# A change to a kernel

A Trainium2 kernel in raw Bass. Each change is traced through the code before it is run; then its result is given, and at the end why.

## The inputs

From the reference program:

~~~python
kernel_name = 'mk_dlrm_tower_d1_rec_r8_537a46'
~~~

The reference program's inputs, by name, type and shape:

~~~text
dense_ctx: float32 [2048, 16]
ids: int32 [2048, 32]
tbl_0: float32 [1250, 256]
tbl_1: float32 [1250, 256]
tbl_2: float32 [1250, 256]
tbl_3: float32 [12500, 256]
tbl_4: float32 [12500, 256]
tbl_5: float32 [1250, 256]
tbl_6: float32 [1000, 256]
tbl_7: float32 [1000, 256]
tbl_8: float32 [12500, 256]
tbl_9: float32 [12500, 256]
tbl_10: float32 [1000, 256]
tbl_11: float32 [12500, 256]
tbl_12: float32 [12500, 256]
tbl_13: float32 [1250, 256]
tbl_14: float32 [12500, 256]
tbl_15: float32 [12500, 256]
tbl_16: float32 [1250, 256]
tbl_17: float32 [1250, 256]
tbl_18: float32 [1000, 256]
tbl_19: float32 [1000, 256]
tbl_20: float32 [1250, 256]
tbl_21: float32 [1250, 256]
tbl_22: float32 [1000, 256]
tbl_23: float32 [1000, 256]
tbl_24: float32 [1250, 256]
tbl_25: float32 [1000, 256]
tbl_26: float32 [1250, 256]
tbl_27: float32 [1000, 256]
tbl_28: float32 [1000, 256]
tbl_29: float32 [1000, 256]
tbl_30: float32 [1000, 256]
tbl_31: float32 [1250, 256]
W_top1: float32 [512, 512]
b_top1: float32 [512]
W_top2: float32 [512, 256]
b_top2: float32 [256]
W_top3: float32 [256, 1]
~~~

## The kernel

This version passes the check below.

~~~python
from contextlib import ExitStack
import concourse.bass as bass
import numpy as np
from concourse import mybir
F32 = mybir.dt.float32
BF16 = mybir.dt.bfloat16
I32 = mybir.dt.int32
ALU = mybir.AluOpType
ACT = mybir.ActivationFunctionType
P = 128
SQ = 32
FG = 4
HOT = 2
HOTS = (2, 1)
HOTS_FIRST = (0, 2)
HOTS_LAST = (2, 0)
PARTS = 3
RING = 3
def slot_order(table_rows):
    by_size = sorted(range(len(table_rows)), key=lambda f: (table_rows[f], -f))
    hot = sorted(by_size[:HOT])
    return hot + [f for f in range(len(table_rows)) if f not in hot]
def pick_order(fields, n_dense):
    n = len(fields)
    half = n // 2
    def row(slot_a, slot_b):
        a, b = sorted((fields[slot_a], fields[slot_b]))
        return a * (n - 1) - a * (a - 1) // 2 + b - a - 1
    order = []
    for j in range(n - 1):
        for k in range(1, half + 1):
            order.append(row(j, j + k) if j + k < n else row(j + k - n, j + 1))
    return order + [n * (n - 1) // 2 + d for d in range(n_dense)]
def schedule(first, last):
    if first:
        order = "t0 t1 t2 d0 t3 t4 d1 t5 t6 d2 t7 d3"
    elif last:
        order = "t0 t1 t2 t3 d0 t4 t5 d1 t6 d2 t7 d3"
    else:
        order = "t0 t1 t2 t3 d0 t4 t5 d1 t6 t7 d2 d3"
    return [({"t": "turn", "d": "dots"}[x[0]], int(x[1:])) for x in order.split()]
def hots(first, last, u):
    return (HOTS_FIRST if first else HOTS_LAST if last else HOTS)[u]
def hots_of(tile, n_tiles):
    return hots(tile < 2, tile >= n_tiles - 2, tile % 2)
def lay_out_ids(ids, fields):
    n_samples, n = ids.shape
    n_tiles = n_samples // P
    out = np.zeros((P, n_tiles, n + HOT), np.int32)
    for t in range(n_tiles):
        hot = hots_of(t, n_tiles)
        of_tile = ids[t * P:(t + 1) * P][:, fields]
        out[:, t, :n - hot] = of_tile[:, hot:].reshape(n - hot, P).T
        out[:, t, n:] = of_tile[:, :HOT]
    return out
def first_rows(n_tiles, table_rows, fields):
    n = len(fields)
    begin = np.concatenate([[0], np.cumsum(table_rows)])
    out = np.zeros((P, n_tiles, n), np.int32)
    for t in range(n_tiles):
        hot = hots_of(t, n_tiles)
        out[:, t, :n - hot] = np.tile(begin[fields[hot:]], P).reshape(n - hot, P).T
    return out
def dlrm_tower(nc, dense, ids, starts, table, table_rows, fields, w1, b1, w2, b2, w3, out):
    TILES, N = starts.shape[1:]
    B = TILES * P
    D = table.shape[1]
    ND = dense.shape[1]
    F1, H1 = w1.shape
    H2 = w2.shape[1]
    STEPS = TILES // 2
    DC = D // P
    NG = N // FG
    Q = P // SQ
    HALF = N // 2
    FC = F1 // P
    C1 = H1 // P
    C2 = H2 // P
    BLOCKS = 4
    BG = SQ // BLOCKS
    USES = NG + BLOCKS
    V = table_rows[fields[0]]
    VC = -(-V // P)
    VP = V // VC
    assert USES % RING == 0 and HOT < FG and VP * VC == V
    assert all(table_rows[f] == V for f in fields[:HOT])
    assert N == SQ and DC == 2 and ND == HALF and F1 == N * HALF and TILES % 2 == 0
    with ExitStack() as ctx:
        def sb(name, shape, dt=F32):
            return ctx.enter_context(nc.sbuf_tensor(name, shape, dt))
        def psum(name, shape):
            return ctx.enter_context(nc.psum_tensor(name, shape, F32))
        def sem(name):
            return ctx.enter_context(nc.semaphore(name))
        ids_all = sb("ids_all", [P, TILES, N + HOT], I32)
        starts_sb = sb("starts_sb", [P, TILES, N], I32)
        rows_all = sb("rows_all", [P, TILES, N], I32)
        rows_now = sb("rows_now", [P, 2, N], I32)
        rows = [sb(f"rows{u}", [P, N - min(HOTS_FIRST[u], HOTS[u], HOTS_LAST[u]), D]) for u in range(2)]
        turned = sb("turned", [P, DC, P, N])
        blocks = sb("blocks", [P, SQ, N])
        squares = sb("squares", [P, N * N])
        picked = sb("picked", [P, 2, F1])
        feats = sb("feats", [P, FC, P])
        hid1 = sb("hid1", [P, C1, P])
        hid2 = sb("hid2", [P, C2, P])
        y_row = sb("y_row", [1, B])
        w1_sb = sb("w1_sb", [P, FC, H1])
        w2_sb = sb("w2_sb", [P, C1, H2])
        w3_sb = sb("w3_sb", [P, C2])
        b1_sb = sb("b1_sb", [P, C1])
        b2_sb = sb("b2_sb", [P, C2])
        ident = sb("ident", [P, P])
        hot_rest = sb("hot_rest", [VP, HOT, VC, D])
        hot_part = sb("hot_part", [VP, PARTS, HOT, VC, D], BF16)
        hot_ids = sb("hot_ids", [P, HOT])
        one_hot = sb("one_hot", [VP, 2, VC, HOT, P], BF16)
        row_int = sb("row_int", [VP, VC], I32)
        row_no = sb("row_no", [VP, VC])
        ring_ps = [psum(f"ring_ps{k}", [P, 2, FG, P]) for k in range(RING)]
        feat_ps = psum("feat_ps", [P, FC, P])
        hid1_ps = feat_ps
        hid2_ps = psum("hid2_ps", [P, FC, P])
        y_ps = hid2_ps[0:1, C2, :]
        ids_ps = hid2_ps[0:VP, 0:HOT, :]
        ids_landed = [sem("first_ids_landed"), sem("ids_landed")]
        rows_known = sem("rows_known")
        rows_now_set = sem("rows_now_set")
        weights_landed = sem("weights_landed")
        ident_zero = sem("ident_zero")
        ident_ready = sem("ident_ready")
        rows_landed = [[sem(f"rows_landed{u}_{g}") for g in range(NG)] for u in range(2)]
        ring_ready = sem("ring_ready")
        ring_moved = [sem("ring_moved_dve"), sem("ring_moved_act")]
        tables_landed = [sem(f"tables_landed{h}") for h in range(HOT)]
        row_ints_made = sem("row_ints_made")
        row_nos_made = sem("row_nos_made")
        parts_made_act = sem("parts_made_act")
        parts_made_dve = sem("parts_made_dve")
        hot_ids_made = sem("hot_ids_made")
        ids_turned = sem("ids_turned")
        one_hot_made = sem("one_hot_made")
        squared = sem("squared")
        pairs_picked = sem("pairs_picked")
        dense_landed = [sem(f"dense_landed{u}") for u in range(2)]
        feat_ready = sem("feat_ready")
        feat_moved = sem("feat_moved")
        hid1_ready = sem("hid1_ready")
        hid1_moved = sem("hid1_moved")
        hid2_ready = sem("hid2_ready")
        hid2_moved = sem("hid2_moved")
        y_ready = sem("y_ready")
        y_moved = sem("y_moved")
        y_stored = sem("y_stored")
        flat = squares[:]
        pairs = bass.AP(flat.tensor, flat.offset + 1, [list(flat.ap[0]), [N + 1, N - 1], [1, HALF]])
        block = ctx.enter_context(nc.Block())
        def hots_next(last, u):
            return not last if u == 1 else hots(False, last, 1) > 0
        def gathers(w, hot):
            return range(max(w * FG - hot, 0), (w + 1) * FG - hot)
        def place_of(order, kind, n):
            return order.index((kind, n))
        def samples_done(b, hot):
            end = (b + 1) * BG * Q * (N - hot)
            return [w for w in range(NG) if w == 0 or gathers(w, hot)[0] * P < end]
        def steps(eng, body):
            body(0, True, False)
            with eng.Fori(1, STEPS - 1) as i:
                body(i, False, False)
            body(STEPS - 1, False, True)
        N_WEIGHTS = 5
        SPLIT_USES = (1, 4, 6, 7)
        IDS_USE = 8
        first_row = [sum(table_rows[:f]) for f in fields[:HOT]]
        @block.sync
        def _(sp):
            for tiles in (slice(0, 2), slice(2, TILES)):
                sp.dma_start(ids_all[:, tiles, :], ids[:, tiles, :]).then_inc(ids_landed[tiles.start // 2], 16)
                sp.dma_start(starts_sb[:, tiles, :], starts[:, tiles, :]).then_inc(ids_landed[tiles.start // 2], 16)
            for h in range(HOT):
                sp.wait_ge(rows_landed[0][h], 16 * FG)
                sp.dma_start(hot_rest[:, h, :, :], table[first_row[h]:first_row[h] + V, :].rearrange("(p c) d -> p c d", c=VC)).then_inc(tables_landed[h], 16)
            sp.wait_ge(rows_landed[0][4], 16 * FG)
            sp.dma_start(w1_sb[:], w1.rearrange("(c p) n -> p c n", p=P)).then_inc(weights_landed, 16)
            sp.dma_start(w2_sb[:], w2.rearrange("(c p) n -> p c n", p=P)).then_inc(weights_landed, 16)
            with nc.allow_non_contiguous_dma(reason="a bias column for each partition, a few hundred elements"):
                sp.dma_start(b1_sb[:], b1.rearrange("(c p) -> p c", p=P)).then_inc(weights_landed, 16)
                sp.dma_start(b2_sb[:], b2.rearrange("(c p) -> p c", p=P)).then_inc(weights_landed, 16)
                sp.dma_start(w3_sb[:], w3.rearrange("(c p) a -> p (c a)", p=P)).then_inc(weights_landed, 16)
            def body(i, first, last):
                for u in range(2):
                    if not first:
                        sp.wait_ge(feat_ready, i * 2 + (u - 1))
                    sp.dma_start(picked[:, u, F1 - ND:], dense[bass.ds(i * (2 * P) + u * P, P), :]).then_inc(dense_landed[u], 16)
            steps(sp, body)
            sp.wait_ge(y_moved, TILES)
            sp.dma_start(out.rearrange("b a -> a b"), y_row[:]).then_inc(y_stored, 16)
            sp.wait_ge(y_stored, 16)
        @block.gpsimd
        def _(pool):
            pool.memset(ident[:], 0.0).then_inc(ident_zero, 1)
            pool.wait_ge(ident_zero, 1)
            pool.affine_select(out=ident[:], in_=ident[:], compare_op=ALU.not_equal, fill=1.0, base=0,
                               pattern=[[-1, P]], channel_multiplier=1).then_inc(ident_ready, 1)
            pool.iota(row_int[:], [[1, VC]], base=0, channel_multiplier=VC).then_inc(row_ints_made, 1)
            def body(i, first, last):
                known = [i * 2 + (u + 1) for u in range(2)]
                turned_count = [i * (4 * USES) + (u - 2) * (2 * USES) + 2 * USES for u in range(2)]
                if not first:
                    known = [pool.snap(x) for x in known]
                    turned_count = [pool.snap(x) for x in turned_count]
                    for count in known + turned_count:
                        pool.compute_val(count)
                for u in range(2):
                    pool.wait_ge(ids_landed[0], 32)
                    pool.wait_ge(rows_now_set, known[u])
                    if not first:
                        pool.wait_ge(ring_ready, turned_count[u])
                    for kind, w in schedule(first and u == 0, last and u == 1):
                        if kind == "turn":
                            for k in gathers(w, hots(first, last, u)):
                                pool.indirect_dma_start(
                                    rows[u][:, k, :], None, table,
                                    bass.IndirectOffsetOnAxis(ap=rows_now[:, u, k:k + 1], axis=0),
                                ).then_inc(rows_landed[u][w], 16)
            steps(pool, body)
        @block.tensor
        def _(pe):
            def ring_free(i, u, first, use):
                if not (first and u == 0 and use < RING):
                    for moved in ring_moved:
                        pe.wait_ge(moved, i * (2 * USES) + (u * USES + use + 1 - RING))
            def look_up(u, hot, bank, c):
                for h in range(hot):
                    for v in range(VC):
                        for part in range(PARTS):
                            pe.matmul(bank[:, h, :], hot_part[:, part, h, v, c * P:(c + 1) * P],
                                      one_hot[:, u, v, h, :], start=(v == 0 and part == 0),
                                      stop=(v == VC - 1 and part == PARTS - 1))
            def turn(i, u, first, last, use, w):
                ring_free(i, u, first, use)
                bank = [ring_ps[use % RING][:, c, :, :] for c in range(DC)]
                hot = hots(first, last, u)
                if w == 0 and hot:
                    if first:
                        pe.wait_ge(parts_made_act, 2 * HOT)
                        pe.wait_ge(parts_made_dve, 2 * HOT)
                    pe.wait_ge(one_hot_made, i * 2 + u)
                    for c in range(DC):
                        look_up(u, hot, bank[c], c)
                n = len(gathers(w, hot))
                if first:
                    before = 0
                else:
                    n_first, n_inner = (len(gathers(w, hot[u])) for hot in (HOTS_FIRST, HOTS))
                    before = i * (16 * n_inner) + 16 * (n_first - n_inner)
                pe.wait_ge(rows_landed[u][w], before + 16 * n)
                for c in range(DC):
                    for k in gathers(w, hot):
                        turned_row = pe.transpose(bank[c][:, (k + hot) % FG, :], rows[u][:, k, c * P:(c + 1) * P], ident[:])
                    turned_row.then_inc(ring_ready, 1)
            def dot(i, u, hot, order, use, b):
                turned_by = max(place_of(order, "turn", w) for w in samples_done(b, hot)) + 1
                for moved in ring_moved:
                    pe.wait_ge(moved, i * (2 * USES) + (u * USES + max(turned_by, use + 1 - RING)))
                for g in range(BG):
                    product = ring_ps[use % RING][:, g // FG, g % FG, :]
                    s = (b * BG + g) * Q
                    for c in range(DC):
                        x = turned[:, c, s:s + Q, :].rearrange("p q f -> p (q f)")
                        last = pe.matmul(product, x, x, start=(c == 0), stop=(c == DC - 1))
                    if g % FG == FG - 1:
                        last.then_inc(ring_ready, 1)
            def turn_ids(n, first_tile):
                pe.wait_ge(hot_ids_made, n)
                if not first_tile:
                    pe.wait_ge(y_moved, n - 1)
                for h in range(HOT):
                    last = pe.transpose(ids_ps[:, h, :], hot_ids[:, h:h + 1].to_broadcast([P, VP]), ident[:])
                last.then_inc(ids_turned, 1)
            def feature(n, v, landed, first_tile):
                pe.wait_ge(pairs_picked, n + 1)
                pe.wait_ge(dense_landed[v], landed)
                if not first_tile:
                    pe.wait_ge(hid1_moved, n * C1)
                for c in range(FC):
                    last = pe.transpose(feat_ps[:, c, :], picked[:, v, c * P:(c + 1) * P], ident[:])
                last.then_inc(feat_ready, 1)
            def layer1(n, first_tile):
                if first_tile:
                    pe.wait_ge(weights_landed, 16 * N_WEIGHTS)
                pe.wait_ge(feat_moved, n + 1)
                for m in range(C1):
                    for c in range(FC):
                        last = pe.matmul(hid1_ps[:, m, :], w1_sb[:, c, m * P:(m + 1) * P], feats[:, c, :],
                                         start=(c == 0), stop=(c == FC - 1))
                last.then_inc(hid1_ready, 1)
            def layer2(n, ids_next=True):
                pe.wait_ge(hid1_moved, n * C1 + C1)
                if ids_next:
                    pe.wait_ge(one_hot_made, n + 1)
                else:
                    pe.wait_ge(y_moved, n)
                for m in range(C2):
                    for c in range(C1):
                        last = pe.matmul(hid2_ps[:, m, :], w2_sb[:, c, m * P:(m + 1) * P], hid1[:, c, :],
                                         start=(c == 0), stop=(c == C1 - 1))
                last.then_inc(hid2_ready, 1)
            def layer3(n):
                pe.wait_ge(hid2_moved, n * C2 + C2)
                for c in range(C2):
                    last = pe.matmul(y_ps, w3_sb[:, c:c + 1], hid2[:, c, :], start=(c == 0), stop=(c == C2 - 1))
                last.then_inc(y_ready, 1)
            pe.wait_ge(ident_ready, 1)
            def body(i, first, last):
                for u in range(2):
                    before = i * 2 + (u - 1)
                    mlp = not (first and u == 0)
                    first_mlp = first and u == 1
                    order = schedule(first and u == 0, last and u == 1)
                    for use, (kind, k) in enumerate(order):
                        if kind == "turn":
                            turn(i, u, first, last, use, k)
                        else:
                            dot(i, u, hots(first, last, u), order, use, k)
                        if mlp and use == 0:
                            feature(before, 1 - u, i * 16 + u * 16, first_mlp)
                        if mlp and use == 2:
                            layer1(before, first_mlp)
                        if mlp and use == 4:
                            layer2(before, ids_next=hots(first, last, u) > 0)
                        if mlp and use == 6:
                            layer3(before)
                        if use == IDS_USE and hots_next(last, u):
                            turn_ids(before + 2, first and u == 0)
            steps(pe, body)
            feature(TILES - 1, 1, STEPS * 16, False)
            layer1(TILES - 1, False)
            layer2(TILES - 1, ids_next=False)
            layer3(TILES - 1)
        def move_turned(eng, copy, c, i, u, hot, use, w):
            eng.wait_ge(ring_ready, i * (4 * USES) + (u * 2 * USES + 2 * use + 1 + c))
            bank = ring_ps[use % RING][:, c, :, :].rearrange("p f s -> p (f s)")
            cold = N - hot
            if w == 0 and hot:
                copy(turned[:, c, :, 0:hot], bank[:, 0:hot * P].rearrange("p (f s) -> p s f", s=P))
            at, end = gathers(w, hot)[0] * P, (gathers(w, hot)[-1] + 1) * P
            shift = (w * FG - hot) * P
            while at < end:
                s, f = divmod(at, cold)
                whole = (end - at) // cold if f == 0 else 0
                if whole:
                    to = at + whole * cold
                    last = copy(turned[:, c, s:s + whole, hot:N],
                                bank[:, at - shift:to - shift].rearrange("p (s f) -> p s f", f=cold))
                else:
                    to = min(end, at + cold - f)
                    last = copy(turned[:, c, s, hot + f:hot + f + to - at], bank[:, at - shift:to - shift])
                at = to
            last.then_inc(ring_moved[c], 1)
        def move_dots(eng, copy, moved, quarters, i, u, use, b):
            eng.wait_ge(ring_ready, i * (4 * USES) + (u * 2 * USES + 2 * use + 2))
            for q in quarters:
                part = slice(q * SQ, (q + 1) * SQ)
                last = copy(blocks[part, b * BG:(b + 1) * BG, :],
                            ring_ps[use % RING][part, :, :, q * N:(q + 1) * N].rearrange("p a g f -> p (a g) f"))
            last.then_inc(moved, 1)
        @block.vector
        def _(dve):
            def move_y(n):
                dve.wait_ge(y_ready, n + 1)
                dve.tensor_copy(y_row[:, bass.ds(n * P, P)].rearrange("a (g q) -> a q g", q=Q),
                                y_ps.rearrange("a (q g) -> a q g", q=Q)).then_inc(y_moved, 1)
            def find_ids(n):
                if not isinstance(n, int) or n > 1:
                    dve.wait_ge(ids_turned, n - 1)
                dve.tensor_copy(hot_ids[:],
                                ids_all[:, bass.ds(n, 1), N:].rearrange("p a f -> p (a f)")).then_inc(hot_ids_made, 1)
            def set_rows(n, slot):
                dve.tensor_copy(rows_now[:, slot, :], rows_all[:, bass.ds(n, 1), :].rearrange("p a f -> p (a f)")).then_inc(rows_now_set, 1)
            def make_one_hot(n, slot):
                dve.wait_ge(ids_turned, n)
                for v in range(VC):
                    last = dve.tensor_scalar(one_hot[:, slot, v, :, :], ids_ps[:], row_no[:, v:v + 1], None, ALU.is_equal)
                last.then_inc(one_hot_made, 1)
            def split(k):
                part, h = divmod(k, HOT)
                dve.wait_ge(parts_made_act, k + 1)
                dve.tensor_tensor((hot_rest[:, h], hot_part[:, 2, h])[part], hot_rest[:, h], hot_part[:, part, h],
                                  ALU.subtract).then_inc(parts_made_dve, 1)
            for tiles in (slice(0, 2), slice(2, TILES)):
                dve.wait_ge(ids_landed[tiles.start // 2], 32)
                dve.tensor_tensor(rows_all[:, tiles, :], ids_all[:, tiles, 0:N], starts_sb[:, tiles, :],
                                  ALU.add).then_inc(rows_known, 1)
                if tiles.start == 0:
                    dve.wait_ge(rows_known, 1)
                    for slot in range(2):
                        set_rows(slot, slot)
            dve.wait_ge(rows_known, 2)
            dve.wait_ge(row_ints_made, 1)
            dve.tensor_copy(row_no[:], row_int[:]).then_inc(row_nos_made, 1)
            dve.wait_ge(row_nos_made, 1)
            def body(i, first, last):
                for u in range(2):
                    n = i * 2 + u
                    if hots_next(last, u):
                        find_ids(n + 1)
                    for use, (kind, k) in enumerate(schedule(first and u == 0, last and u == 1)):
                        if kind == "turn":
                            move_turned(dve, dve.tensor_copy, 0, i, u, hots(first, last, u), use, k)
                            if k == NG - 1 and not last:
                                set_rows(n + 2, u)
                        else:
                            move_dots(dve, dve.tensor_copy, ring_moved[0], range(0, Q // 2), i, u, use, k)
                        if first and u == 0 and use in SPLIT_USES:
                            split(SPLIT_USES.index(use))
                        if use == 6 and not (first and u == 0):
                            move_y(i * 2 + (u - 1))
                        if use == IDS_USE and hots_next(last, u):
                            make_one_hot(n + 1, 1 - u)
                    for moved in ring_moved:
                        dve.wait_ge(moved, i * (2 * USES) + (u + 1) * USES)
                    dve.transpose(squares[:].rearrange("p (j i) -> p j i", j=N),
                                  blocks[:].rearrange("p s j -> p j s")).then_inc(squared, 1)
                    dve.wait_ge(squared, i * 2 + (u + 1))
                    if not first:
                        dve.wait_ge(feat_ready, i * 2 + (u - 1))
                    dve.tensor_copy(picked[:, u, 0:F1 - ND].rearrange("p (j k) -> p j k", k=HALF),
                                    pairs).then_inc(pairs_picked, 1)
            steps(dve, body)
            move_y(TILES - 1)
        @block.scalar
        def _(act):
            def move_feature(n):
                act.wait_ge(feat_ready, n + 1)
                act.copy(feats[:], feat_ps[:]).then_inc(feat_moved, 1)
            def relu1(n):
                act.wait_ge(hid1_ready, n + 1)
                for m in range(C1):
                    act.activation(hid1[:, m, :], hid1_ps[:, m, :], ACT.Relu, bias=b1_sb[:, m:m + 1]).then_inc(hid1_moved, 1)
            def relu2(n):
                act.wait_ge(hid2_ready, n + 1)
                for m in range(C2):
                    act.activation(hid2[:, m, :], hid2_ps[:, m, :], ACT.Relu, bias=b2_sb[:, m:m + 1]).then_inc(hid2_moved, 1)
            def split(k):
                part, h = divmod(k, HOT)
                if part == 0:
                    act.wait_ge(tables_landed[h], 16)
                else:
                    act.wait_ge(parts_made_dve, h + 1)
                act.copy(hot_part[:, part, h], hot_rest[:, h]).then_inc(parts_made_act, 1)
            def body(i, first, last):
                for u in range(2):
                    before = i * 2 + (u - 1)
                    mlp = not (first and u == 0)
                    for use, (kind, k) in enumerate(schedule(first and u == 0, last and u == 1)):
                        if kind == "turn":
                            move_turned(act, act.copy, 1, i, u, hots(first, last, u), use, k)
                        else:
                            if k == 0 and mlp:
                                act.wait_ge(squared, before + 1)
                            move_dots(act, act.copy, ring_moved[1], range(Q // 2, Q), i, u, use, k)
                        if first and u == 0 and use in SPLIT_USES:
                            split(SPLIT_USES.index(use))
                        if mlp and use == 0:
                            move_feature(before)
                        if mlp and use == 2:
                            relu1(before)
                        if mlp and use == 4:
                            relu2(before)
            steps(act, body)
            move_feature(TILES - 1)
            relu1(TILES - 1)
            relu2(TILES - 1)
def kernel(**inputs):
    import numpy as _np
    import concourse.bacc as _bacc
    from concourse import mybir as _mybir
    from concourse.bass_utils import run_bass_kernel_spmd as _run
    nc = _bacc.Bacc("TRN2", target_bir_lowering=False, num_devices=1)
    n_tables = sum(name.startswith("tbl_") for name in inputs)
    laid = {name: _np.ascontiguousarray(a) for name, a in inputs.items()}
    tables = [laid.pop(f"tbl_{f}") for f in range(n_tables)]
    table_rows = [a.shape[0] for a in tables]
    fields = slot_order(table_rows)
    laid["table"] = _np.concatenate(tables, axis=0)
    laid["ids"] = _np.ascontiguousarray(lay_out_ids(laid["ids"], fields))
    laid["starts"] = _np.ascontiguousarray(first_rows(laid["ids"].shape[1], table_rows, fields))
    n_samples, n_dense = laid["dense_ctx"].shape
    laid["dense_ctx"] = _np.ascontiguousarray(
        laid["dense_ctx"].reshape(n_samples // P, SQ, P // SQ, n_dense).transpose(0, 2, 1, 3).reshape(n_samples, n_dense))
    laid["W_top1"] = _np.ascontiguousarray(laid["W_top1"][pick_order(fields, n_dense)])
    arrays = {f"in_{name}": a for name, a in laid.items()}
    arg = {
        name: nc.dram_tensor(f"in_{name}", a.shape, _mybir.dt.from_np(a.dtype), kind="ExternalInput").ap()
        for name, a in laid.items()
    }
    out = nc.dram_tensor("out_0", (n_samples, 1), _mybir.dt.float32, kind="ExternalOutput").ap()
    dlrm_tower(nc, arg["dense_ctx"], arg["ids"], arg["starts"], arg["table"], table_rows, fields,
               arg["W_top1"], arg["b_top1"], arg["W_top2"], arg["b_top2"], arg["W_top3"], out)
    r = _run(nc, [arrays], core_ids=[0])
    return r.results[0]["out_0"]
~~~

## The check

Each version is built for the chip and then run in the instruction-level simulator with its race detector on. The run must end, and the outputs must be finite and agree with the reference within bounds. A version can fail by a data race, a semaphore race, a deadlock, NaN or inf, wrong values, a read of memory that it has not written, or a refusal by the build. The simulator fills memory that was never written with NaN and refuses most reads of bytes that still belong to an earlier tile. The race detector takes semaphore waits and drains, with what follows from them, as order. Queue order serves between TensorE's matmuls and transposes, except in the row-tile case below; on another engine it does not order a compute instruction's write after an earlier compute instruction's read, whatever the distance. It also counts as data races, when nothing orders them, two engines on one PSUM bank and 32-partition quadrant, reads included; two matmuls from different row tiles of one tiling mode into one bank and quadrant; and two Pool instructions in which different Q7 cores both read or both write the same 16 partitions, the cores being counted from each operand's start partition. A wait on an engine's compute instruction covers its earlier compute instructions. Most reads of SBUF or PSUM bytes last written under another tensor's name are refused, padding included.

## Change 1, to the kernel above

~~~diff
--- before.py
+++ after.py
@@ -35,7 +35,7 @@
     if first:
         order = "t0 t1 t2 d0 t3 t4 d1 t5 t6 d2 t7 d3"
     elif last:
-        order = "t0 t1 t2 t3 d0 t4 t5 d1 t6 d2 t7 d3"
+        order = "t0 t1 t2 d0 t3 t4 d1 t5 d2 t6 t7 d3"
     else:
         order = "t0 t1 t2 t3 d0 t4 t5 d1 t6 t7 d2 d3"
     return [({"t": "turn", "d": "dots"}[x[0]], int(x[1:])) for x in order.split()]
@@ -141,7 +141,7 @@
         ids_turned = sem("ids_turned")
         one_hot_made = sem("one_hot_made")
         squared = sem("squared")
-        pairs_picked = sem("pairs_picked")
+        pairs_picked = [sem("pairs_picked_act"), sem("pairs_picked_dve")]
         dense_landed = [sem(f"dense_landed{u}") for u in range(2)]
         feat_ready = sem("feat_ready")
         feat_moved = sem("feat_moved")
@@ -152,8 +152,11 @@
         y_ready = sem("y_ready")
         y_moved = sem("y_moved")
         y_stored = sem("y_stored")
-        flat = squares[:]
-        pairs = bass.AP(flat.tensor, flat.offset + 1, [list(flat.ap[0]), [N + 1, N - 1], [1, HALF]])
+        def pick(copy, u, half):
+            j, end = ((0, HALF - 1), (HALF - 1, N - 1))[half]
+            flat = squares[:]
+            pairs = bass.AP(flat.tensor, flat.offset + (N + 1) * j + 1, [list(flat.ap[0]), [N + 1, end - j], [1, HALF]])
+            return copy(picked[:, u, j * HALF:end * HALF].rearrange("p (j k) -> p j k", k=HALF), pairs)
         block = ctx.enter_context(nc.Block())
         def hots_next(last, u):
             return not last if u == 1 else hots(False, last, 1) > 0
@@ -161,8 +164,8 @@
             return range(max(w * FG - hot, 0), (w + 1) * FG - hot)
         def place_of(order, kind, n):
             return order.index((kind, n))
-        def samples_done(b, hot):
-            end = (b + 1) * BG * Q * (N - hot)
+        def samples_done(products, hot):
+            end = products * Q * (N - hot)
             return [w for w in range(NG) if w == 0 or gathers(w, hot)[0] * P < end]
         def steps(eng, body):
             body(0, True, False)
@@ -171,6 +174,8 @@
             body(STEPS - 1, False, True)
         N_WEIGHTS = 5
         SPLIT_USES = (1, 4, 6, 7)
+        MLP_USES = {"feature": 0, "layer1": 2, "layer2": 4, "layer3": 6}
+        MLP_USES_LAST = {"feature": 1, "layer1": 3, "layer2": 5, "layer3": 7}
         IDS_USE = 8
         first_row = [sum(table_rows[:f]) for f in fields[:HOT]]
         @block.sync
@@ -261,10 +266,15 @@
                         turned_row = pe.transpose(bank[c][:, (k + hot) % FG, :], rows[u][:, k, c * P:(c + 1) * P], ident[:])
                     turned_row.then_inc(ring_ready, 1)
             def dot(i, u, hot, order, use, b):
-                turned_by = max(place_of(order, "turn", w) for w in samples_done(b, hot)) + 1
-                for moved in ring_moved:
-                    pe.wait_ge(moved, i * (2 * USES) + (u * USES + max(turned_by, use + 1 - RING)))
+                waited = 0
                 for g in range(BG):
+                    if g % FG == 0:
+                        turned_by = max(place_of(order, "turn", w) for w in samples_done(b * BG + g + FG, hot)) + 1
+                        count = max(turned_by, use + 1 - RING)
+                        if count > waited:
+                            for moved in ring_moved:
+                                pe.wait_ge(moved, i * (2 * USES) + (u * USES + count))
+                        waited = count
                     product = ring_ps[use % RING][:, g // FG, g % FG, :]
                     s = (b * BG + g) * Q
                     for c in range(DC):
@@ -280,17 +290,18 @@
                     last = pe.transpose(ids_ps[:, h, :], hot_ids[:, h:h + 1].to_broadcast([P, VP]), ident[:])
                 last.then_inc(ids_turned, 1)
             def feature(n, v, landed, first_tile):
-                pe.wait_ge(pairs_picked, n + 1)
+                for half in pairs_picked:
+                    pe.wait_ge(half, n + 1)
                 pe.wait_ge(dense_landed[v], landed)
                 if not first_tile:
                     pe.wait_ge(hid1_moved, n * C1)
                 for c in range(FC):
                     last = pe.transpose(feat_ps[:, c, :], picked[:, v, c * P:(c + 1) * P], ident[:])
                 last.then_inc(feat_ready, 1)
-            def layer1(n, first_tile):
+            def layer1(n, first_tile, moves=1):
                 if first_tile:
                     pe.wait_ge(weights_landed, 16 * N_WEIGHTS)
-                pe.wait_ge(feat_moved, n + 1)
+                pe.wait_ge(feat_moved, n + moves)
                 for m in range(C1):
                     for c in range(FC):
                         last = pe.matmul(hid1_ps[:, m, :], w1_sb[:, c, m * P:(m + 1) * P], feats[:, c, :],
@@ -315,6 +326,7 @@
             pe.wait_ge(ident_ready, 1)
             def body(i, first, last):
                 for u in range(2):
+                    after = MLP_USES_LAST if last and u == 1 else MLP_USES
                     before = i * 2 + (u - 1)
                     mlp = not (first and u == 0)
                     first_mlp = first and u == 1
@@ -324,19 +336,19 @@
                             turn(i, u, first, last, use, k)
                         else:
                             dot(i, u, hots(first, last, u), order, use, k)
-                        if mlp and use == 0:
+                        if mlp and use == after["feature"]:
                             feature(before, 1 - u, i * 16 + u * 16, first_mlp)
-                        if mlp and use == 2:
+                        if mlp and use == after["layer1"]:
                             layer1(before, first_mlp)
-                        if mlp and use == 4:
+                        if mlp and use == after["layer2"]:
                             layer2(before, ids_next=hots(first, last, u) > 0)
-                        if mlp and use == 6:
+                        if mlp and use == after["layer3"]:
                             layer3(before)
                         if use == IDS_USE and hots_next(last, u):
                             turn_ids(before + 2, first and u == 0)
             steps(pe, body)
             feature(TILES - 1, 1, STEPS * 16, False)
-            layer1(TILES - 1, False)
+            layer1(TILES - 1, False, moves=2)
             layer2(TILES - 1, ids_next=False)
             layer3(TILES - 1)
         def move_turned(eng, copy, c, i, u, hot, use, w):
@@ -366,6 +378,9 @@
                 last = copy(blocks[part, b * BG:(b + 1) * BG, :],
                             ring_ps[use % RING][part, :, :, q * N:(q + 1) * N].rearrange("p a g f -> p (a g) f"))
             last.then_inc(moved, 1)
+        def move_feature(copy, wait_ge, n, chunks):
+            wait_ge(feat_ready, n + 1)
+            copy(feats[:, chunks, :], feat_ps[:, chunks, :]).then_inc(feat_moved, 1)
         @block.vector
         def _(dve):
             def move_y(n):
@@ -404,6 +419,7 @@
             def body(i, first, last):
                 for u in range(2):
                     n = i * 2 + u
+                    after = MLP_USES_LAST if last and u == 1 else MLP_USES
                     if hots_next(last, u):
                         find_ids(n + 1)
                     for use, (kind, k) in enumerate(schedule(first and u == 0, last and u == 1)):
@@ -415,33 +431,39 @@
                             move_dots(dve, dve.tensor_copy, ring_moved[0], range(0, Q // 2), i, u, use, k)
                         if first and u == 0 and use in SPLIT_USES:
                             split(SPLIT_USES.index(use))
-                        if use == 6 and not (first and u == 0):
+                        if use == after["layer3"] and not (first and u == 0):
                             move_y(i * 2 + (u - 1))
                         if use == IDS_USE and hots_next(last, u):
                             make_one_hot(n + 1, 1 - u)
                     for moved in ring_moved:
                         dve.wait_ge(moved, i * (2 * USES) + (u + 1) * USES)
-                    dve.transpose(squares[:].rearrange("p (j i) -> p j i", j=N),
-                                  blocks[:].rearrange("p s j -> p j s")).then_inc(squared, 1)
-                    dve.wait_ge(squared, i * 2 + (u + 1))
+                    if not (first and u == 0):
+                        dve.wait_ge(pairs_picked[0], i * 2 + u)
+                    for rows_j in (slice(0, HALF), slice(HALF, N)):
+                        dve.transpose(squares[:, rows_j.start * N:rows_j.stop * N].rearrange("p (j i) -> p j i", i=N),
+                                      blocks[:, :, rows_j].rearrange("p s j -> p j s")).then_inc(squared, 1)
+                    dve.wait_ge(squared, i * 4 + (2 * u + 2))
                     if not first:
                         dve.wait_ge(feat_ready, i * 2 + (u - 1))
-                    dve.tensor_copy(picked[:, u, 0:F1 - ND].rearrange("p (j k) -> p j k", k=HALF),
-                                    pairs).then_inc(pairs_picked, 1)
+                    pick(dve.tensor_copy, u, 1).then_inc(pairs_picked[1], 1)
             steps(dve, body)
+            move_feature(dve.tensor_copy, dve.wait_ge, TILES - 1, slice(FC // 2, FC))
+            dve.wait_ge(hid1_ready, TILES)
+            for m in range(C1 // 2, C1):
+                dve.tensor_scalar(hid1[:, m, :], hid1_ps[:, m, :], b1_sb[:, m:m + 1], 0.0, ALU.add, ALU.max).then_inc(hid1_moved, 1)
+            dve.wait_ge(hid2_ready, TILES)
+            for m in range(C2 // 2, C2):
+                dve.tensor_scalar(hid2[:, m, :], hid2_ps[:, m, :], b2_sb[:, m:m + 1], 0.0, ALU.add, ALU.max).then_inc(hid2_moved, 1)
             move_y(TILES - 1)
         @block.scalar
         def _(act):
-            def move_feature(n):
-                act.wait_ge(feat_ready, n + 1)
-                act.copy(feats[:], feat_ps[:]).then_inc(feat_moved, 1)
-            def relu1(n):
+            def relu1(n, chunks=C1):
                 act.wait_ge(hid1_ready, n + 1)
-                for m in range(C1):
+                for m in range(chunks):
                     act.activation(hid1[:, m, :], hid1_ps[:, m, :], ACT.Relu, bias=b1_sb[:, m:m + 1]).then_inc(hid1_moved, 1)
-            def relu2(n):
+            def relu2(n, chunks=C2):
                 act.wait_ge(hid2_ready, n + 1)
-                for m in range(C2):
+                for m in range(chunks):
                     act.activation(hid2[:, m, :], hid2_ps[:, m, :], ACT.Relu, bias=b2_sb[:, m:m + 1]).then_inc(hid2_moved, 1)
             def split(k):
                 part, h = divmod(k, HOT)
@@ -452,6 +474,7 @@
                 act.copy(hot_part[:, part, h], hot_rest[:, h]).then_inc(parts_made_act, 1)
             def body(i, first, last):
                 for u in range(2):
+                    after = MLP_USES_LAST if last and u == 1 else MLP_USES
                     before = i * 2 + (u - 1)
                     mlp = not (first and u == 0)
                     for use, (kind, k) in enumerate(schedule(first and u == 0, last and u == 1)):
@@ -459,20 +482,24 @@
                             move_turned(act, act.copy, 1, i, u, hots(first, last, u), use, k)
                         else:
                             if k == 0 and mlp:
-                                act.wait_ge(squared, before + 1)
+                                act.wait_ge(squared, i * 4 + 2 * u)
                             move_dots(act, act.copy, ring_moved[1], range(Q // 2, Q), i, u, use, k)
                         if first and u == 0 and use in SPLIT_USES:
                             split(SPLIT_USES.index(use))
-                        if mlp and use == 0:
-                            move_feature(before)
-                        if mlp and use == 2:
+                        if mlp and use == after["feature"]:
+                            move_feature(act.copy, act.wait_ge, before, slice(0, FC))
+                        if mlp and use == after["layer1"]:
                             relu1(before)
-                        if mlp and use == 4:
+                        if mlp and use == after["layer2"]:
                             relu2(before)
+                    act.wait_ge(squared, i * 4 + (2 * u + 1))
+                    if not first:
+                        act.wait_ge(feat_ready, i * 2 + (u - 1))
+                    pick(act.copy, u, 0).then_inc(pairs_picked[0], 1)
             steps(act, body)
-            move_feature(TILES - 1)
-            relu1(TILES - 1)
-            relu2(TILES - 1)
+            move_feature(act.copy, act.wait_ge, TILES - 1, slice(0, FC // 2))
+            relu1(TILES - 1, C1 // 2)
+            relu2(TILES - 1, C2 // 2)
 def kernel(**inputs):
     import numpy as _np
     import concourse.bacc as _bacc
~~~

### Trace

1. The hunks, in order.
- `schedule`: the last tile's order becomes t0 t1 t2 d0 t3 t4 d1 t5 d2 t6 t7 d3.
- `pairs_picked`: two semaphores, one for ACT and one for DVE.
- `pick`: splits the pair copy at j = 15, `squares` to `picked`.
- `samples_done`: counted in products.
- `MLP_USES_LAST`: uses 1, 3, 5, 7 for the last tile.
- `dot`: waits per group of FG products.
- `feature`: waits on both halves.
- `layer1`: takes `moves`.
- PE body: uses `after`.
- `move_feature`: shared, by chunks of `feat_ps`.
- DVE body: two transposes, each incrementing `squared`, and a wait on `pairs_picked[0]`.
- DVE tail: moves chunks of `feat_ps`, `hid1_ps` and `hid2_ps`.
- ACT: `relu1` and `relu2` take chunk counts, a pick is added per tile, and the tail does half.

2. Shapes. The asserts give N = 32, HALF = 16, F1 = 512, so FC = 4, BG = 8, Q = 4, NG = 8, USES = 12. `feat_ps` is [128, 4, 128] fp32, which is 2048 bytes per partition, one whole bank. `ring_ps` holds 3 tensors of 2 banks. With `feat_ps` and `hid2_ps` that makes 8 banks.

3. Does the new last order place each turn before its dots? Hot is 0 there, so cold = 32 and group w covers 512 units. d0, first half: end = 4·4·32 = 512, so w = 0 only. Second half: 1024, so w = 0, 1. d1 with 16 products: 2048, so w up to 3, and t3 sits at place 4, before d1 at 6. d2 with 24 products: 3072, so w up to 5, and t5 at place 7 precedes d2 at 8. d3 needs t7 at place 10 and sits at 11. All precede.

4. Is the first half of a dot under-waited in a middle tile? With hot = 2, four products give end = 480. `gathers(1, 2)[0]` is 2, or 256, so w = 1 is included; w = 2 starts at 768 and lies beyond sample 16. Hot fields come with w = 0, which is always listed. The ring part, `use + 1 - RING`, is inside `count` at g = 0, so the bank is free before the first product. The g = 4 wait is skipped only where its count is no larger. `samples_done` covers what is read.

5. The transposes. The first writes `squares` columns 0:512 from j 0..15, the second 512:1024. Each j is one 32-wide block, so splitting by j keeps block boundaries. ACT's pick reads 33·j + 1 + k for j 0..14, k 0..15, at most 462 + 1 + 15 = 478, inside the first half. Its wait `squared >= i*4 + (2*u + 1)` is met by the first transpose of tile n = 2i+u. DVE's half begins at 496 and waits for both. `picked` columns are 0:240 and 240:496, disjoint from each other and from the dense DMA at 496:512.

6. Can the next tile's transposes overwrite `squares` under a pick? ACT's reads close with `dve.wait_ge(pairs_picked[0], i * 2 + u)`: for tile 1 it asks 1, for tile 2 it asks 2. DVE's own read is ordered through `feature`, which waits on both halves, and DVE's later `y_ready` wait in `move_y`, which precedes the transposes in every tile after the first, the last one included at use 7. `picked[:, u]` against the older `feature` read is guarded on both engines by `feat_ready >= 2i + u - 1`. `blocks` is guarded on ACT by `squared >= i*4 + 2*u`, which counts both transposes of all earlier tiles.

7. Could ACT and DVE lock up? DVE's transposes wait for ACT's `ring_moved`, posted before ACT reaches its pick. ACT's pick waits for `squared`, which DVE posts before its own pick. DVE's `pairs_picked[0]` wait is for the earlier tile. In the last tile, PE's feature comes after use 1, ACT moves after use 1, `layer1` is at 3, `layer2` at 5 and `layer3` at 7, with ring needs three uses back. Its `layer2` asks `y_moved >= TILES - 2`, supplied by u = 0's `move_y`. No cycle appears.

8. Tail semaphores. Before the tail `feat_moved` stands at TILES-1. `layer1(..., moves=2)` asks TILES - 1 + 2 = TILES + 1, so both halves must have arrived. `layer2` asks TILES·C1, every increment of both engines, and `layer3` asks for all of C2. No subset satisfies a wait, and DVE's tail increments start only after `feat_ready` reaches TILES, past the earlier waits. No semaphore race shows here.

9. Are the tail's operands legal? DVE reads one PSUM tensor with a [P, 1] SBUF scalar and an immediate, and writes SBUF; ADD then MAX with 0.0 is relu with bias. `b1_sb` is ordered through `weights_landed` on PE and `hid1_ready`.

10. Do the two engines meet in a PSUM bank in the tail? ACT runs `move_feature(act.copy, act.wait_ge, TILES - 1, slice(0, FC // 2))` and reads `feat_ps[:, 0:2, :]`. DVE runs the same with `slice(FC // 2, FC)` and reads `feat_ps[:, 2:4, :]`. Each has one wait, `wait_ge(feat_ready, n + 1)`, on the same PE increment. Both reads span all 128 partitions, bytes 0:1024 and 1024:2048 of the one 2 KiB bank from step 2.

11. Does anything else order that pair? Before it, DVE ends with its pick and `pairs_picked[1]`; ACT with its pick and `pairs_picked[0]`; PE's `feature` joins both and releases both together. DVE waits for no increment of ACT's copy before its own, and ACT waits for none of DVE's. `feat_moved` is waited on only by PE. The Trainium skill's page on PSUM states that two engines on one bank and quadrant collide, reads against reads included, even at disjoint columns. The check counts that pair too.

12. Does the rest of the kernel share banks this way? `move_turned` gives c = 0 and c = 1 separate banks. `move_dots` gives DVE quarters 0, 1 and ACT quarters 2, 3, different quadrants of 32 partitions. The earlier tiles' `move_feature` is ACT alone. The conflict is new to the tail. It recurs for `hid1_ps`, the same bank, and `hid2_ps`, also one bank, where ACT takes the low chunks and DVE the high ones after a common wait, given C1 and C2 above 1 (they are 4 and 2).

13. Weighing: data, counts and progress all close, so the run would reach the tail with correct values. There two unordered reads by ACT and DVE touch one bank over all four quadrants, on every schedule, since no wait separates them. The forecast is a data race of the PSUM bank kind, first met at the split copy out of `feat_ps`.

Verdict before the run: it fails with a data race (chance of passing: 3 in 100).

### Result

The version failed with a data race.

~~~text
PsumBankConflict: PSUM bank conflict (core 0): Activation READ(feat_ps) and the earlier DVE READ(feat_ps) both use PSUM bank 6, partitions 0-31, and nothing orders them: the earlier instruction is DVE instruction #679 and engine Activation is only synchronized with DVE instructions through #678.
Prior Instruction I-2834 : DVE TensorCopy wait:S[feat_ready]>=16 out=[dt.float32@feats_set+256:[[512, 128], [1, 256]]] in=[dt.float32@feat_ps_set+256:[[512, 128], [1, 256]]]  update:S[feat_moved]++1
Current Instruction I-3223 : ACT TensorCopy wait:S[feat_ready]>=16 out=[dt.float32@feats_set:[[512, 128], [1, 256]]] in=[dt.float32@feat_ps_set:[[512, 128], [1, 256]]]  update:S[feat_moved]++1
~~~

## Trying a fix

Step 10 found this fault. The message's DVE I-2834 and Activation I-3223 are its tail copies from `feat_ps`, bank 6, after `feat_ready` 16. Repair needs separate banks for DVE's chunks there and in step 12's `hid1_ps` and `hid2_ps`; a wait between the engines would serialise the split.

~~~diff
--- before.py
+++ after.py
@@ -124,4 +124,7 @@
         y_ps = hid2_ps[0:1, C2, :]
         ids_ps = hid2_ps[0:VP, 0:HOT, :]
+        tail_ps = ring_ps[0][:, 0, :, :]
+        def home(ps, k, count, tail):
+            return tail_ps if tail and k >= count // 2 else ps
         ids_landed = [sem("first_ids_landed"), sem("ids_landed")]
         rows_known = sem("rows_known")
@@ -290,5 +293,5 @@
                     last = pe.transpose(ids_ps[:, h, :], hot_ids[:, h:h + 1].to_broadcast([P, VP]), ident[:])
                 last.then_inc(ids_turned, 1)
-            def feature(n, v, landed, first_tile):
+            def feature(n, v, landed, first_tile, tail=False):
                 for half in pairs_picked:
                     pe.wait_ge(half, n + 1)
@@ -297,5 +300,5 @@
                     pe.wait_ge(hid1_moved, n * C1)
                 for c in range(FC):
-                    last = pe.transpose(feat_ps[:, c, :], picked[:, v, c * P:(c + 1) * P], ident[:])
+                    last = pe.transpose(home(feat_ps, c, FC, tail)[:, c, :], picked[:, v, c * P:(c + 1) * P], ident[:])
                 last.then_inc(feat_ready, 1)
             def layer1(n, first_tile, moves=1):
@@ -305,8 +308,8 @@
                 for m in range(C1):
                     for c in range(FC):
-                        last = pe.matmul(hid1_ps[:, m, :], w1_sb[:, c, m * P:(m + 1) * P], feats[:, c, :],
+                        last = pe.matmul(home(hid1_ps, m, C1, moves == 2)[:, m, :], w1_sb[:, c, m * P:(m + 1) * P], feats[:, c, :],
                                          start=(c == 0), stop=(c == FC - 1))
                 last.then_inc(hid1_ready, 1)
-            def layer2(n, ids_next=True):
+            def layer2(n, ids_next=True, tail=False):
                 pe.wait_ge(hid1_moved, n * C1 + C1)
                 if ids_next:
@@ -316,5 +319,5 @@
                 for m in range(C2):
                     for c in range(C1):
-                        last = pe.matmul(hid2_ps[:, m, :], w2_sb[:, c, m * P:(m + 1) * P], hid1[:, c, :],
+                        last = pe.matmul(home(hid2_ps, m, C2, tail)[:, m, :], w2_sb[:, c, m * P:(m + 1) * P], hid1[:, c, :],
                                          start=(c == 0), stop=(c == C1 - 1))
                 last.then_inc(hid2_ready, 1)
@@ -348,7 +351,7 @@
                             turn_ids(before + 2, first and u == 0)
             steps(pe, body)
-            feature(TILES - 1, 1, STEPS * 16, False)
+            feature(TILES - 1, 1, STEPS * 16, False, tail=True)
             layer1(TILES - 1, False, moves=2)
-            layer2(TILES - 1, ids_next=False)
+            layer2(TILES - 1, ids_next=False, tail=True)
             layer3(TILES - 1)
         def move_turned(eng, copy, c, i, u, hot, use, w):
@@ -379,7 +382,7 @@
                             ring_ps[use % RING][part, :, :, q * N:(q + 1) * N].rearrange("p a g f -> p (a g) f"))
             last.then_inc(moved, 1)
-        def move_feature(copy, wait_ge, n, chunks):
+        def move_feature(copy, wait_ge, n, chunks, ps=feat_ps):
             wait_ge(feat_ready, n + 1)
-            copy(feats[:, chunks, :], feat_ps[:, chunks, :]).then_inc(feat_moved, 1)
+            copy(feats[:, chunks, :], ps[:, chunks, :]).then_inc(feat_moved, 1)
         @block.vector
         def _(dve):
@@ -448,11 +451,11 @@
                     pick(dve.tensor_copy, u, 1).then_inc(pairs_picked[1], 1)
             steps(dve, body)
-            move_feature(dve.tensor_copy, dve.wait_ge, TILES - 1, slice(FC // 2, FC))
+            move_feature(dve.tensor_copy, dve.wait_ge, TILES - 1, slice(FC // 2, FC), tail_ps)
             dve.wait_ge(hid1_ready, TILES)
             for m in range(C1 // 2, C1):
-                dve.tensor_scalar(hid1[:, m, :], hid1_ps[:, m, :], b1_sb[:, m:m + 1], 0.0, ALU.add, ALU.max).then_inc(hid1_moved, 1)
+                dve.tensor_scalar(hid1[:, m, :], tail_ps[:, m, :], b1_sb[:, m:m + 1], 0.0, ALU.add, ALU.max).then_inc(hid1_moved, 1)
             dve.wait_ge(hid2_ready, TILES)
             for m in range(C2 // 2, C2):
-                dve.tensor_scalar(hid2[:, m, :], hid2_ps[:, m, :], b2_sb[:, m:m + 1], 0.0, ALU.add, ALU.max).then_inc(hid2_moved, 1)
+                dve.tensor_scalar(hid2[:, m, :], tail_ps[:, m, :], b2_sb[:, m:m + 1], 0.0, ALU.add, ALU.max).then_inc(hid2_moved, 1)
             move_y(TILES - 1)
         @block.scalar
~~~

In the tail ACT reads `feat_ps` or `hid2_ps` while DVE reads `tail_ps`, a bank of `ring_ps[0]`. Before PE rewrites it, `pairs_picked` follows both engines' last ring reads; later rewrites wait for every `feat_moved` or `hid1_moved` increment. No space or count changes. The risks are a chunk sent to one bank and read from another, or a later fault that the stopped run hid; both look small. Chance of passing: 90 in 100.

The patched version passed the check.

The run confirms that with DVE's tail chunks in `tail_ps`, a bank of `ring_ps[0]`, the check finds no conflict; the patched version was not run on a chip. The patch cures the fault: it adds no wait and gives up no part of the split. The `hid1_ps` and `hid2_ps` hunks were not run alone, so the pass does not prove that they were needed. The printed code shows no further place to mend.

## Why change 1 failed

The deciding rule is that two engines on one bank and quadrant, with nothing that orders them, conflict, reads and disjoint columns included. It comes from the check and from the Trainium skill's PSUM page.

In the passing kernel ACT alone did `act.copy(feats[:], feat_ps[:])`, which protected the bank.

A chip is at risk too. That page reports ScalarE read against VectorE read raising `PSUM_COLLISION` on 20 of 20 executes when the streams overlap, with mostly wrong data. This kernel on a chip is not run.

The trace in hindsight. Steps 10 and 11 decided it, and both hold.

Step 12's recurrence in `hid1_ps` and `hid2_ps` was not reached by the failing run. It was conditional on C1 and C2 above 1, and they are 4 and 2. The patched version does not have it: for both layers DVE's chunks are written to and read from `tail_ps`, while ACT keeps the old banks.

The closings in steps 3 to 9 were not contradicted. The stopped run did not prove those that concern later work; the patched version, which keeps those lines apart from the banks of the tail, ran to the end and passed.

To carry over. When one engine's PSUM evacuation is split between ScalarE and VectorE, work out which bank and quadrant each half occupies. Disjoint columns of one 2 KiB bank in the same quadrant still conflict, reads included, unless a wait orders the two engines.
